# A change to a kernel

A Trainium2 kernel in raw Bass. Each change is traced through the code before it is run; then its result is given, and at the end why.

## The inputs

From the reference program:

~~~python
kernel_name = 'mk_prb_d1_jaxref_r8_7ed714'
~~~

The reference program's inputs, by name, type and shape:

~~~text
L0_attn_x: float32 [4, 512, 128]
L0_attn_nm_w1: float32 [128, 128]
L0_attn_nm_b1: float32 [128]
L0_attn_nm_w2: float32 [128, 128]
L0_attn_nm_b2: float32 [128]
L0_attn_q_w: float32 [128, 128]
L0_attn_q_b: float32 [128]
L0_attn_k_w: float32 [128, 128]
L0_attn_k_b: float32 [128]
L0_attn_v_w: float32 [128, 128]
L0_attn_v_b: float32 [128]
L0_ffn_gamma: float32 [128]
L0_ffn_beta: float32 [128]
L0_ffn_Wr: float32 [128, 8]
L0_ffn_br: float32 [8]
L0_ffn_W1: float32 [8, 128, 512]
L0_ffn_b1: float32 [8, 512]
L0_ffn_W2: float32 [8, 512, 128]
L0_ffn_b2: float32 [8, 128]
~~~

## The kernel

This version passes the check below. Parts that the changes do not touch are left out, as marked.

~~~python
import concourse.bass as bass
from concourse import mybir
from contextlib import ExitStack
def build(nc, x, nm_w1, nm_b1, nm_w2, nm_b2, q_w, q_b, k_w, k_b, v_w, v_b,
          gamma, beta, Wr, br, W1, b1, W2, b2, out):
    f32 = mybir.dt.float32
    i32 = mybir.dt.int32
    u32 = mybir.dt.uint32
    bf16 = mybir.dt.bfloat16
    ALU = mybir.AluOpType
    ACT = mybir.ActivationFunctionType
    AX = mybir.AxisListType.X
    P = 128
    B, S, H = x.shape
    E, _, F = W1.shape
    K = 2
    N = B * S
    TB = S // P
    NT = N // P
    FC = F // P
    HALF = 32
    WIN = P + 2 * HALF
    CH = WIN - P
    PADK = (TB + 1) * P
    EPS = 1e-5
    SCALE = float(H) ** -0.5
    NEG = -1e30
    ROW = H + 2
# ... lines 29 to 34 stand in the diff
    assert H == P and TB == 4 and MAXBLK == U * IT and N * K // P >= E
    xt = x.rearrange("b (t p) h -> p (b t) h", p=P)
    ot = out.rearrange("b (t p) h -> p (b t) h", p=P)
    disp = nc.dram_tensor("disp", [E * REG + P, ROW], f32, kind="Internal").ap()
# ... lines 39 to 41 left out
    with ctx:
        def sb(name, shape, dt=f32):
            return ctx.enter_context(nc.sbuf_tensor(name, shape, dt))
        def sem(name):
            return ctx.enter_context(nc.semaphore(name))
        ident = sb("ident", [P, P])
        upper = sb("upper", [P, P], bf16)
        ones = sb("ones", [P, P], bf16)
        minus_half = sb("minus_half", [P, TB])
        identb = sb("identb", [P, P], bf16)
        band = sb("band", [P, TB, WIN], bf16)
        iota_e = sb("iota_e", [P, E])
        region = sb("region", [P, E])
        iota_j = sb("iota_j", [1, MAXBLK])
        iota_128 = sb("iota_128", [1, NT])
        one_row = sb("one_row", [1, E])
# ... lines 58 to 66 stand in the diff
        NROWS = E * FC + E + 6
# ... lines 68 to 73 stand in the diff
        x_sb = sb("x_sb", [P, NT, H])
        xn = sb("xn", [P, NT, H])
        stats = sb("stats", [P, 2, NT, 6])
        mv = sb("mv", [P, 2, NT, 2])
# ... lines 78 to 81 left out
        zrow = sb("zrow", [P, NT, K, ROW])
# ... lines 83 to 91 left out
        oh = sb("oh", [P, NT, K, E])
        mask = sb("mask", [P, NT, E], bf16)
        msum = sb("msum", [P, B, E], bf16)
        before = sb("before", [P, B + 1, E], bf16)
# ... lines 96 to 103 stand in the diff
        incl = sb("incl", [1, E])
        past = sb("past", [1, MAXBLK, E])
        pastn = sb("pastn", [1, MAXBLK, E])
        eb = sb("eb", [1, MAXBLK])
        excl = sb("excl", [1, MAXBLK])
        jrel = sb("jrel", [1, MAXBLK])
        startf = sb("startf", [1, MAXBLK])
        start_i = sb("start_i", [1, MAXBLK], i32)
# ... lines 112 to 119 stand in the diff
        nmax = sb("nmax", [P, 2, TB])
        prob = sb("prob", [P, 2, TB, WIN])
        psums = sb("psums", [P, 2, TB])
# ... lines 123 to 129 stand in the diff
        c_tot = sb("c_tot", [H, 1])
# ... lines 131 to 136 stand in the diff
        xgT = sb("xgT", [H, U, P])
        w1c = sb("w1c", [H, U, F + FC])
        hT = sb("hT", [P, U, FC, P])
        ys = sb("ys", [P, U, H])
        yk = sb("yk", [P, K, NT, H])
        bank = [ctx.enter_context(nc.psum_tensor(f"bank{i}", [P, 512], f32)) for i in range(8)]
# ... lines 143 to 145 left out
        s_ps = [bank[i][:, :].rearrange("p (t c) -> p t c", t=2) for i in (0, 1)]
        pTa_ps, pTb_ps = tiles(2), tiles(3)
        logit_ps = bank[4][:, 0:NT * E].rearrange("p (t e) -> p t e", e=E)
        rank_ps = bank[4][:, NT * E:2 * NT * E].rearrange("p (t e) -> p t e", e=E)
        small_ps = bank[7]
        total_ps = bank[4][:, 2 * NT * E:2 * NT * E + E]
# ... lines 152 to 158 stand in the diff
        y_ps = tiles(7)
        x_in = [sem(f"x_in{b}") for b in range(B)]
        rows_in = sem("rows_in")
        w1_in = sem("w1_in")
        w2_in = sem("w2_in")
# ... lines 164 to 169 stand in the diff
        pads_out = sem("pads_out")
        sent = sem("sent")
        xg_in = [sem(f"xg_in{s}") for s in range(U)]
        y_out = [sem(f"y_out{s}") for s in range(U)]
        yk_in = [sem(f"yk_in{b}") for b in range(B)]
        stored = sem("stored")
# ... lines 176 to 201 stand in the diff
            for e in range(E):
                n = sp.value_load(count_i[0:1, e:e + 1], min_val=0, max_val=N)
                sp.dma_start(disp[bass.ds(n + e * REG, P), :], padrow[:, :]).then_inc(pads_out, 16)
            sp.wait_ge(pads_out, 16 * (E + 1))
            sp.wait_ge(sent, 16 * NT * K)
            def load_block(j, s):
                r = sp.value_load(start_i[0:1, bass.ds(j, 1)], min_val=0, max_val=E * REG)
                sp.dma_start(xg[:, s, :], disp[bass.ds(r, P), :]).then_inc(xg_in[s], 16)
            for s in range(U):
                load_block(s, s)
            with sp.Fori(1, IT) as it:
                for s in range(U):
                    sp.wait_ge(xgT_t, U * it - U + s + 1)
                    sp.wait_ge(meta_ok, U * it - U + s + 1)
                    load_block(U * it + s, s)
            for s in range(U):
                sp.wait_ge(y_out[s], 16 * IT)
            for b in range(0, B, 2):
                sp.dma_start(yk[:, 0, TB * b:TB * b + TB, :], yt[:, 0, TB * b:TB * b + TB, :]).then_inc(yk_in[b], 16)
                sp.dma_start(yk[:, 1, TB * b:TB * b + TB, :], yt[:, 1, TB * b:TB * b + TB, :]).then_inc(yk_in[b], 16)
            for b in range(B):
                sp.wait_ge(out_ok, b + 1)
                sp.dma_start(ot[:, TB * b:TB * b + TB, :], acc[:, TB * b:TB * b + TB, :]).then_inc(stored, 16)
            sp.wait_ge(stored, 16 * B)
        @block.gpsimd
# ... lines 227 to 264 stand in the diff
                                minus_half[:, :], ALU.pow).then_inc(done, 1)
                if l == 1:
                    pool.wait_ge(done, b + 1)
                    g.tensor_tensor(nmr[:, TB * b:TB * b + TB], negmean[:, TB * b:TB * b + TB],
                                    rstd[:, 1, TB * b:TB * b + TB], ALU.mult).then_inc(nmr_ok, 1)
            def send(b, k):
# ... lines 271 to 279 stand in the diff
                pool.wait_ge(pos_ok, b + 1)
                pool.wait_ge(gate_ok, b + 1)
                send(b, 0)
# ... lines 283 to 309 stand in the diff
            def norm1_stats(b):
                dve.wait_ge(x_in[b], 16)
                for t in range(TB * b, TB * b + TB):
                    last = v_.bn_stats(stats[:, 0, t, :], x_sb[:, t, :])
# ... lines 314 to 319 left out
                v_.tensor_scalar(veps[:, 0, TB * b:TB * b + TB], mv[:, 0, TB * b:TB * b + TB, 1], EPS, None,
                                 ALU.add).then_inc(var1, 1)
            def norm1_apply(b):
                dve.wait_ge(rstd1, b + 1)
# ... lines 324 to 337 left out
                v_.tensor_scalar(veps[:, 1, TB * b:TB * b + TB], mv[:, 1, TB * b:TB * b + TB, 1], EPS, None,
                                 ALU.add).then_inc(var2, 1)
            def choose(b):
                ts = slice(TB * b, TB * b + TB)
                dve.wait_ge(logit_t, b + 1)
                v_.tensor_tensor(lg[:, ts, :], logit_ps[:, ts, :], br_bc[:, :].unsqueeze(1).to_broadcast([P, TB, E]),
                                 ALU.add).then_inc(lg_ok, 1)
# ... lines 345 to 349 left out
                v_.tensor_tensor(rel[:, ts, :], best[:, ts, :], best[:, ts, 0:1].to_broadcast([P, TB, E]),
                                 ALU.subtract).then_inc(rel_ok, 1)
# ... lines 352 to 355 left out
                v_.tensor_copy(bidxf[:, ts, :], bidx[:, ts, 0:K]).then_inc(idxf_ok, 1)
# ... lines 357 to 362 left out
                v_.tensor_tensor(mask[:, ts, :], oh[:, ts, 0, :], oh[:, ts, 1, :], ALU.add).then_inc(mask_ok, 1)
                dve.wait_ge(mask_ok, b + 1)
                with nc.allow_low_precision("counts up to 16 are exact in bfloat16"):
                    v_.tensor_reduce(msum[:, b, :], mask[:, ts, :].rearrange("p t e -> p e t"), AX,
                                     ALU.add).then_inc(msum_ok, 1)
                dve.wait_ge(msum_ok, b + 1)
                v_.tensor_tensor(before[:, b + 1, :], before[:, b, :], msum[:, b, :], ALU.add).then_inc(before_ok, 1)
            def weights(b):
                ts = slice(TB * b, TB * b + TB)
                dve.wait_ge(erel_ok, b + 1)
                v_.tensor_reduce(esum[:, ts], erel[:, ts, :], AX, ALU.add).then_inc(esum_ok, 1)
                dve.wait_ge(esum_ok, b + 1)
                v_.reciprocal(einv[:, ts], esum[:, ts]).then_inc(einv_ok, 1)
                dve.wait_ge(einv_ok, b + 1)
                v_.tensor_tensor(zrow[:, ts, :, GATE], erel[:, ts, 0:K],
                                 einv[:, ts].unsqueeze(2).to_broadcast([P, TB, K]), ALU.mult).then_inc(gate_ok, 1)
            def place(b):
                ts = slice(TB * b, TB * b + TB)
                dve.wait_ge(rank_t, b + 1)
                v_.tensor_tensor(slot[:, ts, :], rank_ps[:, ts, :], region[:, :].unsqueeze(1).to_broadcast([P, TB, E]),
                                 ALU.add).then_inc(slot_ok, 1)
                dve.wait_ge(slot_ok, b + 1)
                v_.tensor_tensor(ohslot[:, ts, :, :], oh[:, ts, :, :],
                                 slot[:, ts, :].unsqueeze(2).to_broadcast([P, TB, K, E]), ALU.mult).then_inc(ohslot_ok, 1)
                dve.wait_ge(ohslot_ok, b + 1)
                with nc.allow_low_precision("whole numbers below 2 ** 24, summed in float32"):
# ... lines 389 to 408 stand in the diff
                norm1_stats(b)
                norm1_apply(b)
            dve.wait_ge(consts, 1)
            dve.wait_ge(br_in, 16)
            for b in range(B):
                choose(b)
                if b + 2 < B:
                    norm1_stats(b + 2)
                weights(b)
# ... lines 418 to 424 stand in the diff
                ins.then_inc(table, 1)
                dve.wait_ge(table, steps[0])
# ... lines 427 to 436 left out
            v_.tensor_reduce(eb[:, :], past[:, :, :], AX, ALU.add)
            after(v_.tensor_reduce(excl[:, :], pastn[:, :, :], AX, ALU.add))
            v_.tensor_scalar(expert_i[:, :], eb[:, :], float(E - 1), None, ALU.min)
            after(v_.tensor_tensor(jrel[:, :], iota_j[:, :], excl[:, :], ALU.subtract))
# ... lines 441 to 480 stand in the diff
            def relu_half(j, s):
                dve.wait_ge(h_t1, j + 1)
                dve.wait_ge(w1c_ok, j + 1)
                for c in range(FC // 2, FC):
# ... lines 485 to 490 stand in the diff
                if it is not None:
                    dve.wait_ge(y_out[s], 16 * it)
                v_.tensor_scalar(ys[:, s, :], y_ps[:, s, :], meta_g[:, s:s + 1], None, ALU.mult).then_inc(y_ok, 1)
            dve.wait_ge(W1_in, 16)
# ... lines 495 to 500 stand in the diff
                    take_w1(j + 2, (s + 2) % U)
# ... lines 502 to 507 stand in the diff
                for s in range(U):
# ... lines 509 to 541 stand in the diff
            def normed(b):
                act.wait_ge(nmr_ok, b + 1)
                act.wait_ge(xn_ok, b + 1)
                for t in range(TB * b, TB * b + TB):
                    last = a_.activation(zrow[:, t, :, 0:H], xn[:, t, :].unsqueeze(1).to_broadcast([P, K, H]),
                                         ACT.Identity, bias=nmr[:, t:t + 1], scale=rstd[:, 1, t:t + 1])
# ... lines 548 to 571 stand in the diff
                    xn_turned(b + 1)
                    normed(b + 1)
                    hidden(b + 1)
                act.wait_ge(v_t, b + 1)
                a_.activation(v[:, b, 0:TB, :], pv_ps, ACT.Copy)
                a_.activation(v[:, b, TB, :], gd_ps[:, 0, :], ACT.Copy).then_inc(v_ok, 1)
            act.wait_ge(W1_in, 16)
            a_.activation(W1x[:, :, F:F + FC], cols[:, 0:E * FC].rearrange("p (e c) -> p e c", c=FC),
                          ACT.Copy).then_inc(w1b_ok, 1)
            def exps(b):
                for h in range(2):
                    act.wait_ge(nmax_ok, 2 * b + h + 1)
                    for i in (2 * h, 2 * h + 1):
                        last = a_.activation(prob[:, b % 2, i, :], s_ps[h][:, i % 2, 0:WIN], ACT.Exp,
                                             bias=nmax[:, b % 2, i:i + 1], accum_out=psums[:, b % 2, i:i + 1])
# ... lines 587 to 598 stand in the diff
                              bias=cols[:, BE:BE + 1], scale=cols[:, GA:GA + 1]).then_inc(xgT_ok, 1)
            def relu_half(j, s):
# ... lines 601 to 619 left out
            for b in range(1, B, 2):
                act.dma_start(yk[:, 0, TB * b:TB * b + TB, :], yt[:, 0, TB * b:TB * b + TB, :]).then_inc(yk_in[b], 16)
                act.dma_start(yk[:, 1, TB * b:TB * b + TB, :], yt[:, 1, TB * b:TB * b + TB, :]).then_inc(yk_in[b], 16)
        @block.tensor
        def _(pe):
            t_ = nc.tensor
# ... lines 626 to 630 left out
            def hidden(b):
                pe.wait_ge(xnT_ok, b + 1)
                if b >= 1:
                    pe.wait_ge(k_ok, b)
                t_.matmul(bank[2][:, :], w1_sb[:, :], xnT[:, b % 2, :], start=True, stop=True).then_inc(h1_t, 1)
            pe.wait_ge(ident_ok, 1)
# ... lines 637 to 645 stand in the diff
            for b in range(B):
                pe.wait_ge(z_ok, b + 1)
                for i in range(TB):
# ... lines 649 to 657 stand in the diff
                for i in range(TB):
# ... lines 659 to 669 stand in the diff
                r = rank_ps[:, TB * b:TB * b + TB, :]
                t_.matmul(r, upper[:, :], mask[:, TB * b:TB * b + TB, :], start=True, stop=False, skip_group_check=True)
# ... lines 672 to 677 left out
                t_.matmul(r, ones[:, :], before[:, b:b + 1, :].to_broadcast([P, TB, E]),
                          start=False, stop=True, skip_group_check=True).then_inc(rank_t, 1)
                if b + 1 < B:
                    hidden(b + 1)
# ... lines 682 to 699 stand in the diff
            def scores(b):
                pe.wait_ge(q_ok, b + 1)
                for h in range(2):
# ... lines 703 to 708 left out
                    last.then_inc(s_t, 1)
            scores(0)
            pe.wait_ge(v_ok, B)
# ... lines 712 to 727 stand in the diff
                    pe.wait_ge(pTb_ok, b)
                for i in range(TB):
# ... lines 730 to 749 stand in the diff
                    pe.wait_ge(xgT_ok, j)
                t_.transpose(xgT_ps[:, s, :], xg[:, s, 0:H], ident[:, :]).then_inc(xgT_t, 1)
# ... lines 752 to 762 left out
            def second(j, s, e):
                pe.wait_ge(h_act_ok, j + 1)
                pe.wait_ge(h_dve_ok, j + 1)
# ... lines 766 to 780 stand in the diff
                if ahead2:
                    turn_block(j + 2, (s + 2) % U, 16 * it + 16 * ((s + 2) // U) + 16)
# ... lines 783 to 811 left out
~~~

## The check

Each version is built for the chip and then run in the instruction-level simulator with its race detector on. The run must end, and the outputs must be finite and agree with the reference within bounds. A version can fail by a data race, a semaphore race, a deadlock, NaN or inf, wrong values, a read of memory that it has not written, or a refusal by the build. The simulator fills memory that was never written with NaN and refuses most reads of bytes that still belong to an earlier tile.

## Change 1, to the kernel above

~~~diff
--- before.py
+++ after.py
@@ -29,6 +29,8 @@
     GATE, DEST = H, H + 1
     REG = N + P
     MAXBLK = (N * K - E) // P + E
+    POOL_SUMS = (2, 3)
+    CB = B - 2
     NOWHERE = 1 << 20
     U = 3
     IT = MAXBLK // U
@@ -58,9 +60,9 @@
         padrow = sb("padrow", [P, ROW])
         w1_sb = sb("w1_sb", [H, H])
         w2_sb = sb("w2_sb", [H, H])
-        wq_sb = sb("wq_sb", [H, H])
-        wk_sb = sb("wk_sb", [H, H])
-        wv_sb = sb("wv_sb", [H, H])
+        wkqv = sb("wkqv", [H, 3, H])
+        w2T = sb("w2T", [H, H])
+        fold = sb("fold", [H, 3, H])
         wr_sb = sb("wr_sb", [H, E])
         br_bc = sb("br_bc", [P, E])
         vb_bc = sb("vb_bc", [P, H])
@@ -68,6 +70,7 @@
         B2, NB1, NB2, QB, KB, GA, BE = E * FC, E * FC + E, NROWS - 5, NROWS - 4, NROWS - 3, NROWS - 2, NROWS - 1
         rows = sb("rows", [NROWS, H])
         cols = sb("cols", [P, NROWS])
+        kqb = sb("kqb", [P, 2])
         qbs = sb("qbs", [P, 1])
         W1x = sb("W1x", [H, E, F + FC])
         W2s = sb("W2s", [P, E, FC, H])
@@ -96,8 +99,6 @@
         slot = sb("slot", [P, NT, E])
         ohslot = sb("ohslot", [P, NT, K, E])
         pos = sb("pos", [P, NT, K], i32)
-        ohg = sb("ohg", [P, NT, K, E])
-        gfull = sb("gfull", [P, NT, E])
         over = sb("over", [1, E, NT])
         nblk = sb("nblk", [1, E])
         count_i = sb("count_i", [1, E], i32)
@@ -112,8 +113,7 @@
         expert_i = sb("expert_i", [1, MAXBLK], i32)
         xnT = sb("xnT", [H, 2, S])
         xn2T = sb("xn2T", [H, 2, S])
-        h1T = sb("h1T", [H, S])
-        mT = sb("mT", [H, 2, PADK])
+        h1T = sb("h1T", [H, 2, PADK])
         qT = sb("qT", [H, B, S])
         kT = sb("kT", [H, B, PADK])
         v = sb("v", [P, B, TB + 1, H])
@@ -123,7 +123,6 @@
         pinv = sb("pinv", [P, 2, TB])
         pTa = sb("pTa", [P, TB, P])
         pTb = sb("pTb", [CH, TB, P])
-        gT = sb("gT", [E, TB, P])
         acc = sb("acc", [P, NT, H])
         rb1 = sb("rb1", [P, E * FC])
         c_e = sb("c_e", [H, E])
@@ -131,6 +130,9 @@
         bc = sb("bc", [H, E])
         dT = sb("dT", [H, E])
         d_rows = sb("d_rows", [E, H])
+        d_rest = sb("d_rest", [E, 2, H])
+        d_part = sb("d_part", [E, 3, H], bf16)
+        d_terms = sb("d_terms", [3, E, H], bf16)
         xg = sb("xg", [P, U, ROW])
         meta_g = sb("meta_g", [P, U])
         meta_d = sb("meta_d", [P, MAXBLK], i32)
@@ -152,7 +154,10 @@
         cols_ps = small_ps[:, 0:NROWS]
         c_ps = small_ps[:, 136:136 + E]
         d_ps = small_ps[0:E, 256:256 + H]
-        gT_ps = bank[4][0:E, :].rearrange("p (t c) -> p t c", t=TB)
+        w2T_ps = bank[7][:, 128:256]
+        vb_ps = bank[7][:, 256:384]
+        kqb_ps = bank[7][:, 384:386]
+        fold_ps = bank[3][:, 0:3 * H].rearrange("p (a c) -> p a c", a=3)
         pv_ps, gd_ps = tiles(5), tiles(6)
         h_ps = [[bank[i][:, 0:F // 2].rearrange("p (c t) -> p c t", t=P) for i in pair] for pair in ((0, 1), (2, 4), (5, 6))]
         xgT_ps = tiles(3)
@@ -164,6 +169,7 @@
         wr_in = sem("wr_in")
         br_in = sem("br_in")
         wa_in = sem("wa_in")
+        dt_in = sem("dt_in")
         vb_in = sem("vb_in")
         W1_in = sem("W1_in")
         W2_in = sem("W2_in")
@@ -176,26 +182,32 @@
         (consts, ident_ok, cols_t, cols_ok, stat1, var1, rstd1, xn_ok, stat2, var2, rstd2, nmr_ok, z_ok,
          xT_t, zT_t, xnT_ok, xn2T_ok, logit_t, lg_ok, best_ok, rel_ok, erel_ok, esum_ok, einv_ok, gate_ok,
          idx_ok, idxf_ok, oh_ok, mask_ok, msum_ok, before_ok, rank_t, slot_ok, ohslot_ok, pos_ok,
-         ohg_ok, gfull_ok, h1_t, h1_ok, m_t, m_ok, k_t, k_ok, q_t, q_ok, v_t, v_ok,
+         w2T_t, w2T_ok, fold_t, fold_ok, kqb_t, kqb_ok, vb_ok, h1_t, h1_ok, k_t, k_ok, q_t, q_ok, v_t, v_ok,
          total_t, table, table_ok, s_t, nmax_ok, prob_ok, pT_t, pTa_ok, pTb_ok, pinv_ok,
-         pv_t, attn_ok, gT_t, gT_ok, gd_t, acc_ok, base_ok, c_t, cstep, d_ready, dT_t, d_ok,
+         pv_t, xsum_ok, acc_ok, c_t, cstep, d_ready, dT_t, split, d_ok,
          xgT_t, xgT_ok, meta_ok, w1b_ok, w1c_ok, h_t0, h_t1, h_act_ok, h_dve_ok, y_t, y_ok, sum_ok, out_ok,
-         const_step, free_zero) = [sem(n) for n in (
+         const_step, free_zero, psum_ok) = [sem(n) for n in (
              "consts ident_ok cols_t cols_ok stat1 var1 rstd1 xn_ok stat2 var2 rstd2 nmr_ok z_ok "
              "xT_t zT_t xnT_ok xn2T_ok logit_t lg_ok best_ok rel_ok erel_ok esum_ok einv_ok gate_ok "
              "idx_ok idxf_ok oh_ok mask_ok msum_ok before_ok rank_t slot_ok ohslot_ok pos_ok "
-             "ohg_ok gfull_ok h1_t h1_ok m_t m_ok k_t k_ok q_t q_ok v_t v_ok "
+             "w2T_t w2T_ok fold_t fold_ok kqb_t kqb_ok vb_ok h1_t h1_ok k_t k_ok q_t q_ok v_t v_ok "
              "total_t table table_ok s_t nmax_ok prob_ok pT_t pTa_ok pTb_ok pinv_ok "
-             "pv_t attn_ok gT_t gT_ok gd_t acc_ok base_ok c_t cstep d_ready dT_t d_ok "
+             "pv_t xsum_ok acc_ok c_t cstep d_ready dT_t split d_ok "
              "xgT_t xgT_ok meta_ok w1b_ok w1c_ok h_t0 h_t1 h_act_ok h_dve_ok y_t y_ok sum_ok out_ok "
-             "const_step free_zero").split()]
+             "const_step free_zero psum_ok").split()]
         block = ctx.enter_context(nc.Block())
         @block.sync
         def _(sp):
-            for b in range(B):
+            def load_x(b):
                 sp.dma_start(x_sb[:, TB * b:TB * b + TB, :], xt[:, TB * b:TB * b + TB, :]).then_inc(x_in[b], 16)
-            sp.dma_start(rows[0:B2, :], b1.rearrange("e (c p) -> (e c) p", p=P)).then_inc(rows_in, 16)
-            sp.dma_start(rows[B2:B2 + E, :], b2).then_inc(rows_in, 16)
+            load_x(0)
+            sp.dma_start(w1_sb[:, :], nm_w1).then_inc(w1_in, 16)
+            load_x(1)
+            sp.dma_start(w2_sb[:, :], nm_w2).then_inc(w2_in, 16)
+            load_x(2)
+            for i, w in enumerate((k_w, q_w, v_w)):
+                sp.dma_start(wkqv[:, i, :], w).then_inc(wa_in, 16)
+            load_x(3)
             sp.wait_ge(consts, 1)
             sp.dma_start(disp[E * REG:E * REG + P, :], padrow[:, :]).then_inc(pads_out, 16)
             sp.wait_ge(table_ok, 1)
@@ -227,38 +239,40 @@
         def _(pool):
             g = nc.gpsimd
             g.memset(ident[:, :], 0.0)
-            g.memset(identb[:, :], 0.0)
-            g.memset(upper[:, :], 0.0)
-            g.memset(minus_half[:, :], -0.5)
-            g.memset(band[:, :, :], 0.0)
-            g.memset(padrow[:, :], 0.0).then_inc(const_step, 1)
+            g.memset(minus_half[:, :], -0.5).then_inc(const_step, 1)
             pool.wait_ge(const_step, 1)
             g.affine_select(out=ident[:, :], in_=ident[:, :], compare_op=ALU.not_equal, fill=1.0,
                             base=0, pattern=[[-1, P]], channel_multiplier=1).then_inc(ident_ok, 1)
-            g.affine_select(out=identb[:, :], in_=identb[:, :], compare_op=ALU.not_equal, fill=1.0,
-                            base=0, pattern=[[-1, P]], channel_multiplier=1)
-            g.memset(padrow[:, DEST:DEST + 1], float(NOWHERE))
-            g.affine_select(out=upper[:, :], in_=upper[:, :], compare_op=ALU.is_ge, fill=1.0,
-                            base=0, pattern=[[-1, P]], channel_multiplier=1)
-            g.affine_select(out=band[:, :, :], in_=band[:, :, :], compare_op=ALU.is_ge, fill=NEG,
-                            base=0, pattern=[[0, TB], [1, WIN]], channel_multiplier=-1).then_inc(const_step, 1)
-            pool.wait_ge(const_step, 2)
-            g.affine_select(out=band[:, :, :], in_=band[:, :, :], compare_op=ALU.is_ge, fill=NEG,
-                            base=2 * HALF, pattern=[[0, TB], [-1, WIN]], channel_multiplier=1).then_inc(const_step, 1)
-            pool.wait_ge(const_step, 3)
-            g.memset(band[:, 0, 0:HALF], NEG)
-            g.memset(band[:, TB - 1, HALF + P:WIN], NEG)
-            g.iota(iota_e[:, :], pattern=[[1, E]], base=0, channel_multiplier=0,
-                   allow_small_or_imprecise_dtypes=True)
-            g.iota(region[:, :], pattern=[[REG, E]], base=0, channel_multiplier=0,
-                   allow_small_or_imprecise_dtypes=True)
-            g.iota(iota_j[:, :], pattern=[[1, MAXBLK]], base=0, channel_multiplier=0,
-                   allow_small_or_imprecise_dtypes=True)
-            g.iota(iota_128[:, :], pattern=[[P, NT]], base=0, channel_multiplier=0,
-                   allow_small_or_imprecise_dtypes=True)
-            g.iota(zrow[:, :, :, DEST:DEST + 1].rearrange("p t k o -> p t (k o)"),
-                   pattern=[[P, NT], [N, K]], base=0, channel_multiplier=1,
-                   allow_small_or_imprecise_dtypes=True).then_inc(consts, 1)
+            def constants():
+                g.memset(identb[:, :], 0.0)
+                g.memset(upper[:, :], 0.0)
+                g.memset(band[:, :, :], 0.0)
+                g.memset(padrow[:, :], 0.0).then_inc(const_step, 1)
+                pool.wait_ge(const_step, 2)
+                g.affine_select(out=identb[:, :], in_=identb[:, :], compare_op=ALU.not_equal, fill=1.0,
+                                base=0, pattern=[[-1, P]], channel_multiplier=1)
+                g.memset(padrow[:, DEST:DEST + 1], float(NOWHERE))
+                g.affine_select(out=upper[:, :], in_=upper[:, :], compare_op=ALU.is_ge, fill=1.0,
+                                base=0, pattern=[[-1, P]], channel_multiplier=1)
+                g.affine_select(out=band[:, :, :], in_=band[:, :, :], compare_op=ALU.is_ge, fill=NEG,
+                                base=0, pattern=[[0, TB], [1, WIN]], channel_multiplier=-1).then_inc(const_step, 1)
+                g.iota(iota_e[:, :], pattern=[[1, E]], base=0, channel_multiplier=0,
+                       allow_small_or_imprecise_dtypes=True)
+                g.iota(region[:, :], pattern=[[REG, E]], base=0, channel_multiplier=0,
+                       allow_small_or_imprecise_dtypes=True)
+                g.iota(iota_j[:, :], pattern=[[1, MAXBLK]], base=0, channel_multiplier=0,
+                       allow_small_or_imprecise_dtypes=True)
+                g.iota(iota_128[:, :], pattern=[[P, NT]], base=0, channel_multiplier=0,
+                       allow_small_or_imprecise_dtypes=True)
+                g.iota(zrow[:, :, :, DEST:DEST + 1].rearrange("p t k o -> p t (k o)"),
+                       pattern=[[P, NT], [N, K]], base=0, channel_multiplier=1,
+                       allow_small_or_imprecise_dtypes=True)
+                pool.wait_ge(const_step, 3)
+                g.affine_select(out=band[:, :, :], in_=band[:, :, :], compare_op=ALU.is_ge, fill=NEG,
+                                base=2 * HALF, pattern=[[0, TB], [-1, WIN]], channel_multiplier=1).then_inc(const_step, 1)
+                pool.wait_ge(const_step, 4)
+                g.memset(band[:, 0, 0:HALF], NEG)
+                g.memset(band[:, TB - 1, HALF + P:WIN], NEG).then_inc(consts, 1)
             def inverse_root(l, b, var, done):
                 pool.wait_ge(var, b + 1)
                 g.tensor_tensor(rstd[:, l, TB * b:TB * b + TB], veps[:, l, TB * b:TB * b + TB],
@@ -271,9 +285,11 @@
                 for t in range(TB * b, TB * b + TB):
                     g.indirect_dma_start(disp[:, :], bass.IndirectOffsetOnAxis(ap=pos[:, t, k:k + 1], axis=0),
                                          zrow[:, t, k, :], None).then_inc(sent, 16)
-            for b in range(2):
-                inverse_root(0, b, var1, rstd1)
-                inverse_root(1, b, var2, rstd2)
+            inverse_root(0, 0, var1, rstd1)
+            constants()
+            inverse_root(1, 0, var2, rstd2)
+            inverse_root(0, 1, var1, rstd1)
+            inverse_root(1, 1, var2, rstd2)
             for b in range(B):
                 if b + 2 < B:
                     inverse_root(0, b + 2, var1, rstd1)
@@ -283,27 +299,18 @@
                 if b + 2 < B:
                     inverse_root(1, b + 2, var2, rstd2)
                 send(b, 1)
-            def take_meta(j, s, value):
-                pool.wait_ge(xg_in[s], value)
-                g.tensor_copy(meta_g[:, s:s + 1], xg[:, s, GATE:GATE + 1])
-                g.tensor_copy(meta_d[:, j:j + 1], xg[:, s, DEST:DEST + 1]).then_inc(meta_ok, 1)
             def send_back(j, s):
                 pool.wait_ge(y_ok, j + 1)
+                pool.wait_ge(meta_ok, j + 1)
                 g.indirect_dma_start(ysel[:, :], bass.IndirectOffsetOnAxis(ap=meta_d[:, j:j + 1], axis=0),
                                      ys[:, s, :], None, bounds_check=K * N - 1, oob_is_err=False).then_inc(y_out[s], 16)
-            pool.wait_ge(vb_in, 16)
-            for b in range(B):
-                a = acc[:, TB * b:TB * b + TB, :]
-                pool.wait_ge(acc_ok, b + 1)
-                g.tensor_tensor(a, a, x_sb[:, TB * b:TB * b + TB, :], ALU.add).then_inc(base_ok, 1)
-                pool.wait_ge(base_ok, 2 * b + 1)
-                g.tensor_tensor(a, a, vb_bc[:, :].unsqueeze(1).to_broadcast([P, TB, H]), ALU.add).then_inc(base_ok, 1)
-            for s in range(U):
-                take_meta(s, s, 16)
             for j in range(MAXBLK):
                 send_back(j, j % U)
-                if j + U < MAXBLK:
-                    take_meta(j + U, j % U, 16 * (j // U) + 32)
+            for b in POOL_SUMS:
+                ts = slice(TB * b, TB * b + TB)
+                pool.wait_ge(yk_in[b], 32)
+                pool.wait_ge(acc_ok, B)
+                g.tensor_tensor(acc[:, ts, :], acc[:, ts, :], yk[:, 0, ts, :], ALU.add).then_inc(psum_ok, 1)
         @block.vector
         def _(dve):
             v_ = nc.vector
@@ -389,20 +396,16 @@
                     v_.tensor_reduce(pos[:, ts, :].rearrange("p t k -> p (t k)"),
                                      ohslot[:, ts, :, :].rearrange("p t k e -> p (t k) e"), AX,
                                      ALU.add).then_inc(pos_ok, 1)
-            def spread(b):
-                ts = slice(TB * b, TB * b + TB)
-                dve.wait_ge(gate_ok, b + 1)
-                v_.tensor_tensor(ohg[:, ts, :, :].rearrange("p t k e -> p (t k) e"),
-                                 oh[:, ts, :, :].rearrange("p t k e -> p (t k) e"),
-                                 zrow[:, ts, :, GATE:GATE + 1].rearrange("p t k o -> p (t k) o").to_broadcast([P, TB * K, E]),
-                                 ALU.mult).then_inc(ohg_ok, 1)
-                dve.wait_ge(ohg_ok, b + 1)
-                v_.tensor_tensor(gfull[:, ts, :], ohg[:, ts, 0, :], ohg[:, ts, 1, :], ALU.add).then_inc(gfull_ok, 1)
+            def maxima(b):
+                for h in range(2):
+                    dve.wait_ge(s_t, 2 * b + h + 1)
+                    v_.tensor_reduce(nmax[:, b % 2, 2 * h:2 * h + 2], s_ps[h][:, :, 0:WIN], AX, ALU.max,
+                                     negate=True).then_inc(nmax_ok, 1)
             v_.memset(before[:, 0, :], 0.0)
             v_.memset(ones[:, :], 1.0)
             v_.memset(one_row[:, :], 1.0)
-            v_.memset(mT[:, :, 0:HALF], 0.0)
-            v_.memset(mT[:, :, HALF + S:PADK], 0.0)
+            v_.memset(h1T[:, :, 0:HALF], 0.0)
+            v_.memset(h1T[:, :, HALF + S:PADK], 0.0)
             v_.memset(kT[:, :, 0:HALF], 0.0)
             v_.memset(kT[:, :, HALF + S:PADK], 0.0).then_inc(free_zero, 1)
             for b in range(2):
@@ -418,7 +421,11 @@
                 place(b)
                 if b + 2 < B:
                     norm1_apply(b + 2)
-                spread(b)
+                if b == 0:
+                    dve.wait_ge(vb_in, 16)
+                    dve.wait_ge(kqb_t, 1)
+                    v_.tensor_tensor(vb_bc[:, :], vb_bc[:, :], vb_ps, ALU.add).then_inc(vb_ok, 1)
+            maxima(0)
             steps = [0]
             def after(ins):
                 steps[0] += 1
@@ -441,40 +448,52 @@
             after(v_.tensor_scalar(startf[:, :], eb[:, :], float(REG), None, ALU.mult))
             after(v_.scalar_tensor_tensor(startf[:, :], jrel[:, :], float(P), startf[:, :], ALU.mult, ALU.add))
             v_.tensor_scalar(start_i[:, :], startf[:, :], float(E * REG), None, ALU.min).then_inc(table_ok, 1)
-            dve.wait_ge(c_t, 1)
-            v_.tensor_tensor(c_e[:, :], c_ps, cols[:, B2:B2 + E], ALU.add).then_inc(cstep, 1)
-            dve.wait_ge(cstep, 1)
-            v_.tensor_reduce(c_tot[:, :], c_e[:, :], AX, ALU.add)
-            v_.tensor_tensor(bc[:, :], cols[:, B2:B2 + E], c_e[:, :], ALU.subtract).then_inc(cstep, 1)
-            dve.wait_ge(cstep, 2)
-            v_.tensor_scalar(dT[:, :], bc[:, :], c_tot[:, 0:1], None, ALU.add).then_inc(d_ready, 1)
-            def maxima(b):
-                for h in range(2):
-                    dve.wait_ge(s_t, 2 * b + h + 1)
-                    v_.tensor_reduce(nmax[:, b % 2, 2 * h:2 * h + 2], s_ps[h][:, :, 0:WIN], AX, ALU.max,
-                                     negate=True).then_inc(nmax_ok, 1)
+            def constant_rows():
+                dve.wait_ge(c_t, 1)
+                v_.tensor_tensor(c_e[:, :], c_ps, cols[:, B2:B2 + E], ALU.add).then_inc(cstep, 1)
+                dve.wait_ge(cstep, 1)
+                v_.tensor_reduce(c_tot[:, :], c_e[:, :], AX, ALU.add)
+                v_.tensor_tensor(bc[:, :], cols[:, B2:B2 + E], c_e[:, :], ALU.subtract).then_inc(cstep, 1)
+                dve.wait_ge(cstep, 2)
+                v_.tensor_scalar(dT[:, :], bc[:, :], c_tot[:, 0:1], None, ALU.add).then_inc(d_ready, 1)
+            def split_rows():
+                dve.wait_ge(dT_t, 1)
+                v_.tensor_copy(d_rows[:, :], d_ps).then_inc(split, 1)
+                dve.wait_ge(split, 1)
+                v_.tensor_copy(d_part[:, 0, :], d_rows[:, :]).then_inc(split, 1)
+                dve.wait_ge(split, 2)
+                v_.tensor_tensor(d_rest[:, 0, :], d_rows[:, :], d_part[:, 0, :], ALU.subtract).then_inc(split, 1)
+                dve.wait_ge(split, 3)
+                v_.tensor_copy(d_part[:, 1, :], d_rest[:, 0, :]).then_inc(split, 1)
+                dve.wait_ge(split, 4)
+                v_.tensor_tensor(d_rest[:, 1, :], d_rest[:, 0, :], d_part[:, 1, :], ALU.subtract).then_inc(split, 1)
+                dve.wait_ge(split, 5)
+                v_.tensor_copy(d_part[:, 2, :], d_rest[:, 1, :]).then_inc(d_ok, 1)
             def attention_end(b):
-                ts = slice(TB * b, TB * b + TB)
+                xs = x_sb[:, TB * b:TB * b + TB, :]
+                v_.tensor_tensor(xs, xs, xn[:, TB * b:TB * b + TB, :], ALU.add).then_inc(xsum_ok, 1)
                 dve.wait_ge(pT_t, b + 1)
-                if b == 0:
-                    dve.wait_ge(dT_t, 1)
-                    v_.tensor_copy(d_rows[:, :], d_ps).then_inc(d_ok, 1)
                 v_.tensor_copy(pTb[:, :, :], pTb_ps[0:CH, :, :]).then_inc(pTb_ok, 1)
                 v_.reciprocal(pinv[:, b % 2, :], psums[:, b % 2, :]).then_inc(pinv_ok, 1)
+                dve.wait_ge(xsum_ok, 2 * b + 1)
+                dve.wait_ge(vb_ok, 1)
+                v_.tensor_tensor(xs, xs, vb_bc[:, :].unsqueeze(1).to_broadcast([P, TB, H]), ALU.add).then_inc(xsum_ok, 1)
+                dve.wait_ge(xsum_ok, 2 * b + 2)
                 dve.wait_ge(pinv_ok, b + 1)
                 dve.wait_ge(pv_t, b + 1)
                 for i in range(TB):
                     t = TB * b + i
-                    last = v_.scalar_tensor_tensor(acc[:, t, :], pv_ps[:, i, :], pinv[:, b % 2, i:i + 1], xn[:, t, :],
+                    last = v_.scalar_tensor_tensor(acc[:, t, :], pv_ps[:, i, :], pinv[:, b % 2, i:i + 1], x_sb[:, t, :],
                                                    ALU.mult, ALU.add)
-                last.then_inc(attn_ok, 1)
-                dve.wait_ge(attn_ok, b + 1)
-                v_.tensor_tensor(acc[:, ts, :], gd_ps, acc[:, ts, :], ALU.add).then_inc(acc_ok, 1)
-            maxima(0)
+                last.then_inc(acc_ok, 1)
             for b in range(B):
                 if b + 1 < B:
                     maxima(b + 1)
+                if b == CB:
+                    constant_rows()
                 attention_end(b)
+                if b == CB:
+                    split_rows()
             def take_w1(j, s):
                 e = dve.value_load(expert_i[0:1, bass.ds(j, 1)], min_val=0, max_val=E - 1)
                 v_.tensor_copy(w1c[:, s, :], W1x[:, bass.ds(e, 1), :].rearrange("p o f -> p (o f)")).then_inc(w1c_ok, 1)
@@ -485,6 +504,10 @@
                     last = v_.tensor_scalar(hT[:, s, c, :], h_ps[s][1][:, c - FC // 2, :], w1c[:, s, F + c:F + c + 1], 0.0,
                                             ALU.add, ALU.max)
                 last.then_inc(h_dve_ok, 1)
+            def take_meta(j, s, value):
+                dve.wait_ge(xg_in[s], value)
+                v_.tensor_copy(meta_g[:, s:s + 1], xg[:, s, GATE:GATE + 1])
+                v_.tensor_copy(meta_d[:, bass.ds(j, 1)], xg[:, s, DEST:DEST + 1]).then_inc(meta_ok, 1)
             def weigh(j, s, it):
                 dve.wait_ge(y_t, j + 1)
                 dve.wait_ge(meta_ok, j + 1)
@@ -495,6 +518,8 @@
             dve.wait_ge(w1b_ok, 1)
             take_w1(0, 0)
             take_w1(1, 1)
+            take_meta(0, 0, 16)
+            take_meta(1, 1, 16)
             relu_half(0, 0)
             def expert_step(j, s, it, ahead2, ahead1):
                 if ahead2:
@@ -502,6 +527,9 @@
                 if ahead1:
                     relu_half(j + 1, (s + 1) % U)
                 weigh(j, s, it)
+                if ahead2:
+                    loads = (s + 2) // U + 1
+                    take_meta(j + 2, (s + 2) % U, 16 * loads if it is None else 16 * it + 16 * loads)
             for s in range(U):
                 expert_step(s, s, None, True, True)
             with dve.Fori(1, IT - 1) as it:
@@ -509,33 +537,27 @@
                     expert_step(U * it + s, s, it, True, True)
             for s in range(U):
                 expert_step(U * (IT - 1) + s, s, IT - 1, s + 2 < U, s + 1 < U)
-            for n, b in enumerate(range(B)):
+            for b in range(B):
                 ts = slice(TB * b, TB * b + TB)
                 dve.wait_ge(yk_in[b], 32)
-                dve.wait_ge(base_ok, 2 * B)
-                v_.tensor_tensor(acc[:, ts, :], acc[:, ts, :], yk[:, 0, ts, :], ALU.add).then_inc(sum_ok, 1)
-                dve.wait_ge(sum_ok, n + 1)
+                if b in POOL_SUMS:
+                    dve.wait_ge(psum_ok, POOL_SUMS.index(b) + 1)
+                else:
+                    v_.tensor_tensor(acc[:, ts, :], acc[:, ts, :], yk[:, 0, ts, :], ALU.add).then_inc(sum_ok, 1)
+                    dve.wait_ge(sum_ok, b + 1)
                 v_.tensor_tensor(acc[:, ts, :], acc[:, ts, :], yk[:, 1, ts, :], ALU.add).then_inc(out_ok, 1)
         @block.scalar
         def _(act):
             a_ = nc.scalar
             for i, src in enumerate((nm_b1, nm_b2, q_b, k_b, gamma, beta)):
                 act.dma_start(rows[NB1 + i:NB1 + i + 1, :], src.unsqueeze(0)).then_inc(rows_in, 16)
-            act.dma_start(w1_sb[:, :], nm_w1).then_inc(w1_in, 16)
-            act.dma_start(w2_sb[:, :], nm_w2).then_inc(w2_in, 16)
+            act.dma_start(rows[0:B2, :], b1.rearrange("e (c p) -> (e c) p", p=P)).then_inc(rows_in, 16)
+            act.dma_start(rows[B2:B2 + E, :], b2).then_inc(rows_in, 16)
             act.dma_start(wr_sb[:, :], Wr).then_inc(wr_in, 16)
             act.dma_start(br_bc[:, :], br.partition_broadcast(P)).then_inc(br_in, 16)
-            act.dma_start(wk_sb[:, :], k_w).then_inc(wa_in, 16)
-            act.dma_start(wq_sb[:, :], q_w).then_inc(wa_in, 16)
-            act.dma_start(wv_sb[:, :], v_w).then_inc(wa_in, 16)
             act.dma_start(vb_bc[:, :], v_b.partition_broadcast(P)).then_inc(vb_in, 16)
             act.dma_start(W2s[:, :, :, :], W2.rearrange("e (c p) h -> p e c h", p=P)).then_inc(W2_in, 16)
             act.dma_start(W1x[:, :, 0:F], W1.rearrange("e h f -> h e f")).then_inc(W1_in, 16)
-            act.wait_ge(cols_t, 1)
-            a_.activation(cols[:, :], cols_ps, ACT.Copy).then_inc(cols_ok, 1)
-            act.wait_ge(cols_ok, 1)
-            a_.activation(qbs[:, :], cols[:, QB:QB + 1], ACT.Copy, scale=SCALE)
-            a_.activation(rb1[:, :], cols[:, 0:E * FC], ACT.Relu).then_inc(cols_ok, 1)
             def xn_turned(b):
                 act.wait_ge(xT_t, b + 1)
                 a_.activation(xnT[:, b % 2, :], xT_ps.rearrange("p t c -> p (t c)"), ACT.Copy).then_inc(xnT_ok, 1)
@@ -548,24 +570,35 @@
                 last.then_inc(z_ok, 1)
             def hidden(b):
                 act.wait_ge(h1_t, b + 1)
-                a_.activation(h1T[:, :], bank[2][:, :], ACT.Relu, bias=cols[:, NB1:NB1 + 1]).then_inc(h1_ok, 1)
+                a_.activation(h1T[:, b % 2, HALF:HALF + S], bank[2][:, :], ACT.Relu,
+                              bias=cols[:, NB1:NB1 + 1]).then_inc(h1_ok, 1)
             xn_turned(0)
+            act.wait_ge(cols_t, 1)
+            a_.activation(cols[:, :], cols_ps, ACT.Copy).then_inc(cols_ok, 1)
+            act.wait_ge(w2T_t, 1)
+            a_.activation(w2T[:, :], w2T_ps, ACT.Copy).then_inc(w2T_ok, 1)
+            act.wait_ge(cols_ok, 1)
+            a_.activation(rb1[:, :], cols[:, 0:E * FC], ACT.Relu).then_inc(cols_ok, 1)
+            act.wait_ge(free_zero, 1)
+            hidden(0)
             normed(0)
-            hidden(0)
-            act.wait_ge(free_zero, 1)
-            act.wait_ge(cols_ok, 2)
+            act.wait_ge(fold_t, 1)
+            a_.activation(fold[:, :, :], fold_ps, ACT.Copy).then_inc(fold_ok, 1)
+            act.wait_ge(kqb_t, 1)
+            a_.activation(kqb[:, 0:1], kqb_ps[:, 0:1], ACT.Identity, bias=cols[:, KB:KB + 1])
+            a_.activation(kqb[:, 1:2], kqb_ps[:, 1:2], ACT.Identity, bias=cols[:, QB:QB + 1]).then_inc(kqb_ok, 1)
+            act.wait_ge(kqb_ok, 1)
+            a_.activation(qbs[:, :], kqb[:, 1:2], ACT.Copy, scale=SCALE).then_inc(kqb_ok, 1)
+            act.wait_ge(kqb_ok, 2)
             for b in range(B):
                 act.wait_ge(zT_t, b + 1)
                 a_.activation(xn2T[:, b % 2, :], zT_ps.rearrange("p t c -> p (t c)"), ACT.Identity,
                               bias=cols[:, BE:BE + 1], scale=cols[:, GA:GA + 1]).then_inc(xn2T_ok, 1)
-                act.wait_ge(m_t, b + 1)
-                a_.activation(mT[:, b % 2, HALF:HALF + S], bank[3][:, :], ACT.Identity,
-                              bias=cols[:, NB2:NB2 + 1]).then_inc(m_ok, 1)
                 act.wait_ge(rel_ok, b + 1)
                 a_.activation(erel[:, TB * b:TB * b + TB, :], rel[:, TB * b:TB * b + TB, :], ACT.Exp).then_inc(erel_ok, 1)
                 act.wait_ge(k_t, b + 1)
                 a_.activation(kT[:, b, HALF:HALF + S], bank[2][:, :], ACT.Identity,
-                              bias=cols[:, KB:KB + 1]).then_inc(k_ok, 1)
+                              bias=kqb[:, 0:1]).then_inc(k_ok, 1)
                 act.wait_ge(q_t, b + 1)
                 a_.activation(qT[:, b, :], bank[3][:, :], ACT.Identity, bias=qbs[:, 0:1], scale=SCALE).then_inc(q_ok, 1)
                 if b + 1 < B:
@@ -587,12 +620,14 @@
                     last.then_inc(prob_ok, 1)
             exps(0)
             for b in range(B):
-                act.wait_ge(gT_t, b + 1)
-                a_.activation(gT[:, :, :], gT_ps, ACT.Copy).then_inc(gT_ok, 1)
                 act.wait_ge(pT_t, b + 1)
                 a_.activation(pTa[:, :, :], pTa_ps, ACT.Copy).then_inc(pTa_ok, 1)
                 if b + 1 < B:
                     exps(b + 1)
+                if b == CB:
+                    act.wait_ge(d_ok, 1)
+                    for i in range(3):
+                        act.dma_start(d_terms[i:i + 1, :, :], d_part[:, i, :]).then_inc(dt_in, 16)
             def turn_block(j, s):
                 act.wait_ge(xgT_t, j + 1)
                 a_.activation(xgT[:, s, :], xgT_ps[:, s, :], ACT.Identity,
@@ -637,9 +672,18 @@
             turn_xn(0)
             pe.wait_ge(rows_in, 16 * 8)
             t_.transpose(cols_ps, rows[:, :], ident[0:NROWS, 0:NROWS]).then_inc(cols_t, 1)
+            pe.wait_ge(w2_in, 16)
+            t_.transpose(w2T_ps, w2_sb[:, :], ident[:, :]).then_inc(w2T_t, 1)
             pe.wait_ge(w1_in, 16)
             hidden(0)
-            pe.wait_ge(w2_in, 16)
+            pe.wait_ge(w2T_ok, 1)
+            pe.wait_ge(wa_in, 48)
+            t_.matmul(fold_ps, w2T[:, :], wkqv[:, :, :], start=True, stop=True).then_inc(fold_t, 1)
+            pe.wait_ge(cols_ok, 2)
+            for i in range(2):
+                t_.matmul(kqb_ps[:, i:i + 1], wkqv[:, i, :], cols[:, NB2:NB2 + 1], start=True, stop=True)
+            t_.matmul(vb_ps, cols[:, NB2:NB2 + 1].to_broadcast([H, P]), wkqv[:, 2, :],
+                      start=True, stop=True).then_inc(kqb_t, 1)
             pe.wait_ge(wr_in, 16)
             pe.wait_ge(free_zero, 1)
             pe.wait_ge(consts, 1)
@@ -649,9 +693,9 @@
                     last = t_.transpose(zT_ps[:, i, :], zrow[:, TB * b + i, 0, 0:H], ident[:, :])
                 last.then_inc(zT_t, 1)
                 pe.wait_ge(h1_ok, b + 1)
-                if b >= 1:
-                    pe.wait_ge(q_ok, b)
-                t_.matmul(bank[3][:, :], w2_sb[:, :], h1T[:, :], start=True, stop=True).then_inc(m_t, 1)
+                if b == 0:
+                    pe.wait_ge(fold_ok, 1)
+                t_.matmul(bank[2][:, :], fold[:, 0, :], h1T[:, b % 2, HALF:HALF + S], start=True, stop=True).then_inc(k_t, 1)
                 pe.wait_ge(xn2T_ok, b + 1)
                 if b >= 1:
                     pe.wait_ge(slot_ok, b)
@@ -659,11 +703,9 @@
                     last = t_.matmul(logit_ps[:, TB * b + i, :], xn2T[:, b % 2, i * P:(i + 1) * P], wr_sb[:, :],
                                      start=True, stop=True)
                 last.then_inc(logit_t, 1)
-                if b == 0:
-                    pe.wait_ge(wa_in, 48)
-                pe.wait_ge(m_ok, b + 1)
-                t_.matmul(bank[2][:, :], wk_sb[:, :], mT[:, b % 2, HALF:HALF + S], start=True, stop=True).then_inc(k_t, 1)
-                t_.matmul(bank[3][:, :], wq_sb[:, :], mT[:, b % 2, HALF:HALF + S], start=True, stop=True).then_inc(q_t, 1)
+                if b >= 1:
+                    pe.wait_ge(q_ok, b)
+                t_.matmul(bank[3][:, :], fold[:, 1, :], h1T[:, b % 2, HALF:HALF + S], start=True, stop=True).then_inc(q_t, 1)
                 if b + 1 < B:
                     turn_xn(b + 1)
                 pe.wait_ge(mask_ok, b + 1)
@@ -682,18 +724,9 @@
                 if b >= 1:
                     pe.wait_ge(v_ok, b)
                 for i in range(TB + 1):
-                    last = t_.matmul(pv_ps[:, i, :] if i < TB else gd_ps[:, 0, :], mT[:, b % 2, i * P:(i + 1) * P],
-                                     wv_sb[:, :], start=True, stop=True)
+                    last = t_.matmul(pv_ps[:, i, :] if i < TB else gd_ps[:, 0, :], h1T[:, b % 2, i * P:(i + 1) * P],
+                                     fold[:, 2, :], start=True, stop=True)
                 last.then_inc(v_t, 1)
-                if b == B - 2:
-                    pe.wait_ge(cols_ok, 2)
-                    pe.wait_ge(W2_in, 16)
-                for e in range(max(0, b - B + 2) * E // 2, max(0, b - B + 3) * E // 2):
-                    for c in range(FC):
-                        last = t_.matmul(c_ps[:, e:e + 1], W2s[:, e, c, :], rb1[:, e * FC + c:e * FC + c + 1],
-                                         start=(c == 0), stop=(c == FC - 1))
-                if b == B - 1:
-                    last.then_inc(c_t, 1)
             pe.wait_ge(before_ok, B)
             pe.wait_ge(slot_ok, B)
             t_.matmul(total_ps, ones[:, :], before[:, B, :], start=True, stop=True).then_inc(total_t, 1)
@@ -712,16 +745,13 @@
             for b in range(B):
                 if b + 1 < B:
                     scores(b + 1)
-                if b == 0:
-                    pe.wait_ge(d_ready, 1)
-                    t_.transpose(d_ps, dT[:, :], ident[:, :]).then_inc(dT_t, 1)
-                    pe.wait_ge(table, 1)
-                pe.wait_ge(gfull_ok, b + 1)
-                if b >= 1:
-                    pe.wait_ge(gT_ok, b)
-                for i in range(TB):
-                    last = t_.transpose(gT_ps[:, i, :], gfull[:, TB * b + i, :], ident[:, :])
-                last.then_inc(gT_t, 1)
+                if b == CB:
+                    pe.wait_ge(W2_in, 16)
+                    for e in range(E):
+                        for c in range(FC):
+                            last = t_.matmul(c_ps[:, e:e + 1], W2s[:, e, c, :], rb1[:, e * FC + c:e * FC + c + 1],
+                                             start=(c == 0), stop=(c == FC - 1))
+                    last.then_inc(c_t, 1)
                 pe.wait_ge(prob_ok, 2 * b + 2)
                 if b >= 1:
                     pe.wait_ge(pTa_ok, b)
@@ -730,20 +760,17 @@
                     t_.transpose(pTa_ps[:, i, :], prob[:, b % 2, i, 0:P], ident[:, :])
                     last = t_.transpose(pTb_ps[0:CH, i, :], prob[:, b % 2, i, P:WIN], ident[:, :])
                 last.then_inc(pT_t, 1)
-                if b == 0:
-                    pe.wait_ge(d_ok, 1)
-                pe.wait_ge(gT_ok, b + 1)
+                pe.wait_ge(pTa_ok, b + 1)
+                pe.wait_ge(pTb_ok, b + 1)
                 if b >= 1:
                     pe.wait_ge(acc_ok, b)
-                for i in range(TB):
-                    last = t_.matmul(gd_ps[:, i, :], gT[:, i, :], d_rows[:, :], start=True, stop=True)
-                last.then_inc(gd_t, 1)
-                pe.wait_ge(pTa_ok, b + 1)
-                pe.wait_ge(pTb_ok, b + 1)
                 for i in range(TB):
                     t_.matmul(pv_ps[:, i, :], pTa[:, i, :], v[:, b, i, :], start=True, stop=False)
                     last = t_.matmul(pv_ps[:, i, :], pTb[:, i, :], v[0:CH, b, i + 1, :], start=False, stop=True)
                 last.then_inc(pv_t, 1)
+                if b == CB:
+                    pe.wait_ge(d_ready, 1)
+                    t_.transpose(d_ps, dT[:, :], ident[:, :]).then_inc(dT_t, 1)
             def turn_block(j, s, value):
                 pe.wait_ge(xg_in[s], value)
                 if not isinstance(j, int) or j >= 1:
@@ -766,15 +793,17 @@
                 if not isinstance(j, int) or j >= 1:
                     pe.wait_ge(y_ok, j)
                 for c in range(FC):
-                    last = t_.matmul(y_ps[:, s, :], hT[:, s, c, :],
+                    t_.matmul(y_ps[:, s, :], hT[:, s, c, :],
                                      W2s[:, bass.ds(e, 1), c, :].rearrange("p o h -> p (o h)"),
-                                     start=(c == 0), stop=(c == FC - 1))
-                last.then_inc(y_t, 1)
+                                     start=(c == 0), stop=False)
+                t_.matmul(y_ps[:, s, :], ones[0:3, :], d_terms[:, bass.ds(e, 1), :].rearrange("p o h -> p (o h)"),
+                          start=False, stop=True).then_inc(y_t, 1)
             pe.wait_ge(table_ok, 1)
             turn_block(0, 0, 16)
             turn_block(1, 1, 16)
             first(0, 0)
             pe.wait_ge(acc_ok, B)
+            pe.wait_ge(dt_in, 48)
             def expert_step(it, s, ahead2, ahead1):
                 j = U * it + s
                 e = expert_of(j)
~~~

### Trace

**Step 1. Hunks in order.**
- Constants `POOL_SUMS`, `CB = B - 2`.
- SBUF: `wkqv`, `w2T`, `fold`, `kqb`, `d_rest`, `d_part`, `d_terms` come in; `ohg`, `gfull`, `mT`, `gT` and the single weight tiles go; `h1T` becomes padded with two slots.
- PSUM: `gT_ps` goes; bank 7 gains `w2T_ps` (128:256), `vb_ps` (256:384), `kqb_ps` (384:386); bank 3 gains `fold_ps`.
- Semaphores of the dropped work go, with `dt_in`, `split`, `xsum_ok`, `psum_ok` among those added.
- SP loads x, w1, w2 and k/q/v weights; ACT loads all rows.
- Pool puts most constants after `inverse_root(0, 0, ...)`, drops the base sums and metadata, and adds two output sums.
- DVE: `spread` goes; `vb_bc` fold, early `maxima(0)`, `constant_rows`, `split_rows`, in-place x sums and `take_meta` arrive.
- ACT: startup reordered, `mT` evacuation removed, `d_terms` DMAs added.
- PE: fold matmuls, k/q/v from `h1T`, c and d rows at `b == CB`, a K=3 bias matmul in `second`.

**Step 2. Sizes and algebra.** E=8, B=4, FC=4 fit the printed assertion: N=2048, MAXBLK=(4096-8)//128+8=39, U=3, IT=13, NROWS=46. `fold` is `w2T.T @ wkqv`, that is w2 times each weight. Index 0 is k, 1 is q, 2 is v, matching the loads. `kqb_ps` holds b2 times wk and wq; `vb_ps` holds b2 times wv on every row. Softmax weights sum to one, so moving the v bias into `vb_bc` is exact algebra. The pads of `h1T` are zeroed, and PE and ACT wait `free_zero`.

**Step 3. Pool constants.** `const_step` reaches 1 at `minus_half`, 2 at `padrow`, 3 after the first band select, 4 after the second; each wait names the value just before. `rstd1` for block 0 needs `minus_half` only. `norm1_apply(0)` feeds `var2`, so `inverse_root(1, 0)` does not block for ever. Counts: `rows_in` gets 6+2 DMAs against `16 * 8`, `wa_in` three against 48.

**Step 4. Bank 7 at start.** PE issues:

`t_.transpose(cols_ps, rows[:, :], ...).then_inc(cols_t, 1)`
`pe.wait_ge(w2_in, 16)`
`t_.transpose(w2T_ps, w2_sb[:, :], ident[:, :]).then_inc(w2T_t, 1)`

ACT issues, after `xn_turned(0)`:

`act.wait_ge(cols_t, 1)`
`a_.activation(cols[:, :], cols_ps, ACT.Copy).then_inc(cols_ok, 1)`

`cols_ps` is `small_ps[:, 0:NROWS]` and `small_ps = bank[7]`; `w2T_ps` is `bank[7][:, 128:256]`. Columns 0:46 and 128:256 are disjoint bytes of the same bank, on all four quadrants. Is the second PE write ordered against ACT's read? PE waits only `w2_in`, raised by an SP DMA that does not depend on ACT. The first `cols_ok` wait on PE is `pe.wait_ge(cols_ok, 2)`, after the fold matmul. `w2T_ok` also comes too late. ACT waits `cols_t`, which precedes the write. Nothing orders the pair in either direction.

The Trainium skill's PSUM page says a TensorE write and a ScalarE read on one bank and quadrant collide at disjoint columns too, and that PSUM must be guarded by bank. This is an unordered bank access. In a likely timing ACT is still in `xn_turned(0)` when PE writes `w2T_ps`, so actual overlap is not certain; the missing order is.

**Step 5. Other bank 7 users.** The kqb and vb matmuls follow `w2T_ok` and `cols_ok` 2. ACT reads `kqb_ps` and DVE reads `vb_ps`, both on `kqb_t`. Can these two reads meet? DVE first passes `place(0)`, which waits `rank_t`; that rank follows logits, which wait `xn2T_ok`, which ACT raises only after `act.wait_ge(kqb_ok, 2)`. Ordered. `c_ps` at b=2 comes long after the vb read through `nmax_ok` and `prob_ok`. `d_ps` waits `d_ready`, after c was read. `y_ps` waits `acc_ok` B, and `split_rows` precedes block 3's `acc_ok`.

**Step 6. Banks 2 and 3.** k into bank 2 waits `h1_ok` b+1; `hidden(b+1)` waits `k_ok`. q into bank 3 for b=0 follows `fold_ok`; later ones wait `q_ok` b. For `h1T`, ACT writes slot 0 for block 2 on `h1_t` 3, whose matmul comes after block 0's q and v matmuls; matmuls complete in program order. These hold.

**Step 7. Deadlock at CB=2.** DVE: `maxima(3)`, `constant_rows` (waits `c_t`), `attention_end(2)`, `split_rows` (waits `dT_t`). PE: `scores(3)`, c matmuls, transposes, waits `pTa_ok` 3 and `pTb_ok` 3, pv, then `d_ready`, d transpose. ACT: pTa(2), `exps(3)`, then `d_ok`. No cycle. Removing the `table` wait with `gT_ps` leaves bank 4 next used by `h_ps`, after `table_ok`.

**Step 8. Rows and `second`.** Are the three bf16 parts sound? Each copy and subtraction waits the previous `split` value, and `d_ok` sits on the last. The DMAs raise `dt_in` to 48, which PE awaits before the expert steps. The K=3 matmul adds `d_e` to each row before the gate, equal to the old gate-weighted sum. The DMA pairs a `[1, E, H]` destination with an `[E, H]` source of equal element count; the printed lines do not settle the builder's shape rule.

**Step 9. Metadata.** Blocks 0 and 1 use 16. In the first round s=0,1,2 take blocks 2,3,4 at 16,32,32. At it=5, s=0 takes block 17, slot 2, at 96. At the last, it=12, s=0 takes block 38 at 208=16*13. SP reloads only after `meta_ok` and `xgT_t`. Pool waits `meta_ok` j+1 before its index read. Consistent.

**Step 10. Output.** DVE uses `sum_ok` 1,2 for blocks 0,1, and `psum_ok` 1,2 for blocks 2,3 from Pool, which waited `acc_ok` B. `xsum_ok` runs 2b+1, 2b+2. Clean.

**Step 11. Weighing.** One finding stands: PE's write of `w2T_ps` and ACT's read of `cols_ps` share bank 7 with no order. Elsewhere the kernel guards by bank: `xgT_ps` and `y_ps` wait for the preceding block though their columns differ. It comes at startup, before any other doubt. The forecast is a race report there; the remaining chance is that the detector counts only real overlap in time and ACT's copy runs late enough.

Verdict before the run: it fails with a data race (chance of passing: 35 in 100).

### Result

The version failed with a data race.

~~~text
PsumBankConflict: PSUM bank conflict (core 0): Activation READ(bank7) and the earlier PE WRITE(bank7) both use PSUM bank 7, partitions 0-31, and nothing orders them: the earlier instruction is PE instruction #6 and engine Activation is only synchronized with PE instructions through #5.
Prior Instruction I-1593 :  PE Matmult wait:S[w2_in]>=16 out=[dt.float32@bank7_set+128:[[512, 128], [1, 128]]] in=[dt.float32@ident_set:[[128, 128], [1, 128]], dt.float32@w2_sb_set:[[128, 128], [1, 128]]] start_tensor_calc=True stop_tensor_calc=True is_transpose=True tile_size=(128, 128) tile_position=(0, 0)  update:S[w2T_t]++1
Current Instruction I-1394 : ACT Activation wait:S[cols_t]>=1 out=[dt.float32@cols_set:[[46, 128], [1, 46]]] in=[dt.float32@bank7_set:[[512, 128], [1, 46]], 0, 1, 0] func=ActivationFunctionType.Copy  update:S[cols_ok]++1
~~~

## Trying a fix

Step 4 found it: PE instruction #6 is the `w2T_ps` transpose waiting only `w2_in` >= 16; the Activation is the `cols_ps` copy, and its `cols_t` synchronizes it through #5. PE must wait `cols_ok` 1 before that bank 7 write.

~~~diff
--- before.py
+++ after.py
@@ -674,4 +674,5 @@
             t_.transpose(cols_ps, rows[:, :], ident[0:NROWS, 0:NROWS]).then_inc(cols_t, 1)
             pe.wait_ge(w2_in, 16)
+            pe.wait_ge(cols_ok, 1)
             t_.transpose(w2T_ps, w2_sb[:, :], ident[:, :]).then_inc(w2T_t, 1)
             pe.wait_ge(w1_in, 16)
~~~

`cols_ok` 1 marks the completed read, so the write follows it. ACT needs only `xT_t` and `cols_t` first, both raised earlier by PE, hence no cycle. The second `cols_ok` increment follows `w2T_t`, so this wait does not race with it. Steps 5 to 7 hold for the other banks. The main risk is a fault hidden behind this early stop, in left-out lines, the metadata or the bf16 rows. Chance of passing: 80 in 100.

The patched version passed the check.

The run confirms that the added `cols_ok` wait orders the pair and that no other checked fault was hidden behind it; the patched version was not run on a chip. The patch cures the fault. It gives up the overlap of PE's `w2T_ps` transpose, and of `hidden(0)` behind it, with ACT's `cols` copy. Moving `act.wait_ge(w2T_t, 1)` above that copy would also order the two, with the write first.

## Why change 1 failed

The message names the bank, the partitions and the missing order; the Trainium skill's PSUM page gives the harm: a TensorE write and a ScalarE read of one bank and quadrant collide even at disjoint columns, raising `PSUM_COLLISION` and mostly returning wrong data to the reader. Before the change PE wrote nothing else to bank 7 at startup, and the `c_ps` matmuls stood behind `pe.wait_ge(cols_ok, 2)`. A chip is open to that harm whenever the two overlap in time; how often they would is not run.

The trace in hindsight. Step 4 decided it, and it rested on printed lines alone. The recounts agree: 8*4+8+6 = 46 rows, as the printed access pattern shows; (4096-8)//128+8 = 39 blocks; block 17 at 96 and block 38 at 208.

The result settles step 11's doubt whether the detector needs real overlap: the message objects because "nothing orders them". Step 8's doubt about the `[1, E, H]` destination of the `d_terms` DMAs is settled for the builder by the patched version, which passed with those lines unchanged.

To carry over. When a change puts a new PE output into spare columns of a PSUM bank, check that every access by ScalarE or VectorE to that bank in the same quadrants, read or write, is ordered with the PE write, either before it or after it, since the Trainium skill's PSUM page counts by bank and quadrant, not by column.
